# A change to a kernel

A Trainium2 kernel in raw Bass. Each change is traced through the code before it is run; then its result is given, and at the end why.

## The inputs

From the reference program:

~~~python
kernel_name = 'mk_adj_preln_d4_adj_r2_c3cbf2'
~~~

The reference program's inputs, by name, type and shape:

~~~text
x: float32 [64, 128, 256]
adj: float32 [128, 128]
L0_gnn_Wq: float32 [256, 256]
L0_gnn_Wk: float32 [256, 256]
L0_gnn_Wv: float32 [256, 256]
L1_gnn_W: float32 [256, 256]
L1_gnn_a: float32 [512, 1]
L1_gnn_beta: float32 [1]
L2_gnn_weight: float32 [256, 256]
L2_gnn_bias: float32 [256]
L3_gnn_Wq: float32 [256, 256]
L3_gnn_bq: float32 [256]
L3_gnn_Wk: float32 [256, 256]
L3_gnn_bk: float32 [256]
L3_gnn_Wv: float32 [256, 256]
L3_gnn_bv: float32 [256]
L3_gnn_Wo: float32 [256, 256]
L3_gnn_bo: float32 [256]
~~~

## The kernel

This version passes the check below. Parts that the changes do not touch are left out, as marked.

~~~python
from contextlib import ExitStack
import numpy as np
import concourse.bass as bass
from concourse import mybir
F32 = mybir.dt.float32
F32R = mybir.dt.float32r
ALU = mybir.AluOpType
ACT = mybir.ActivationFunctionType
AX_X = mybir.AxisListType.X
def gnn_stack_kernel(nc, x, adj, w):
    GRAPHS, N, D = x.shape
    PAIRS = GRAPHS // 2
    C = D // 128
    HEADS = 8
    HD = D // HEADS
    R = 128 // HD
    EPS = 1e-5
    ALPHA = 0.2
    QSCALE = float(HD) ** -0.5
    out = w["out"]
    assert N == 128 and C == 2 and HD == 32 and GRAPHS % 2 == 0
    with ExitStack() as ctx:
        def sb(name, shape, dt=F32):
            return ctx.enter_context(nc.sbuf_tensor(name, shape, dt))
        def sem(name):
            return ctx.enter_context(nc.semaphore(name))
        bank = [ctx.enter_context(nc.psum_tensor(f"bank{i}", [128, 512], F32)) for i in range(8)]
        xs = sb("xs", [128, GRAPHS, D])
        ident = sb("ident", [128, 128])
        ones = sb("ones", [128, 128])
        adj_sb = sb("adj_sb", [128, N])
        m_qk = [sb(f"m_qk{k}", [128, C, D], F32R) for k in range(2)]
        wv0T = [sb(f"wv0T{k}", [128, C, D], F32R) for k in range(2)]
        w1 = sb("w1", [128, C, D + 2])
        beta = sb("beta", [128, 1])
        nadjT = sb("nadjT", [128, N])
        w2 = [sb(f"w2_{k}", [128, C, D], F32R) for k in range(2)]
        rows = sb("rows", [128, 3, D])
        mbias = sb("mbias", [128, N])
        wq3 = [sb(f"wq3_{k}", [128, C, D], F32R) for k in range(2)]
# ... lines 41 to 52 left out
        xn = sb("xn", [128, 2, D])
        xn2 = sb("xn2", [128, 2, D])
        hT = sb("hT", [128, C, 2, N])
        hTs = [sb(f"hTs{k}", [128, C, 2, N], F32R) for k in range(2)]
        yTs = [[sb(f"yTs{b}{k}", [128, C, 2, N], F32R) for k in range(2)] for b in range(2)]
        tT = sb("tT", [128, C, 2, N])
        val = sb("val", [128, 2, D + 2])
        val1 = sb("val1", [128, 2, D + 2])
        relm = sb("relm", [128, 2, N])
        relsq = sb("relsq", [128, 2, N])
        norm2 = sb("norm2", [128, 2])
        rnorm = sb("rnorm", [128, 2])
        wide = [sb(f"wide{g}", [128, HEADS, N]) for g in range(2)]
        prob = [sb(f"prob{g}", [128, HEADS, N]) for g in range(2)]
# ... lines 67 to 71 left out
        adj_pair = adj_sb[:, :].unsqueeze(1).to_broadcast([128, 2, N])
        mbias_pair = mbias[:, :].unsqueeze(1).to_broadcast([128, 2, N])
        def x_of(p, g):
            return xs[:, bass.ds(2 * p + g, 1), :].rearrange("p a d -> p (a d)")
        def x_pair(p):
            return xs[:, bass.ds(2 * p, 2), :]
        def since(n):
            return max(n, 0) if isinstance(n, int) else n
        def layer_norm_stats(dve, p, dve_step, stats_ready, b=0):
            for g in range(2):
                ins = nc.vector.bn_stats(stats[:, b, g, :], x_of(p, g))
            ins.then_inc(dve_step, 1)
            dve.wait_ge(dve_step, 1)
            dve.wait_ge(dve_step, 2 * p + 1)
            for g in range(2):
                ins = nc.vector.bn_aggr(mv[:, b, g, :], stats[:, b, g, :])
            ins.then_inc(dve_step, 1)
            dve.wait_ge(dve_step, 2 * p + 2)
            nc.vector.tensor_scalar(nmean[:, b, :], mv[:, b, :, 0], -1.0, None, ALU.mult)
            nc.vector.tensor_scalar(vare[:, b, :], mv[:, b, :, 1], EPS, None, ALU.add).then_inc(stats_ready, 1)
        def inverse_root(pool, p, stats_ready, rstd_ready, b=0):
            pool.wait_ge(stats_ready, p + 1)
            nc.gpsimd.tensor_tensor(rstd[:, b, :], vare[:, b, :], mhalf[:, :], ALU.pow).then_inc(rstd_ready, 1)
        def root_and_shift(pool, p, stats_ready, rstd_ready, shift_ready, b=0):
            inverse_root(pool, p, stats_ready, rstd_ready, b)
            pool.wait_ge(rstd_ready, p + 1)
            nc.gpsimd.tensor_tensor(shift[:, b, :], nmean[:, b, :], rstd[:, b, :], ALU.mult).then_inc(shift_ready, 1)
        wld = sem("c_weights_loaded")
        c_id0, c_id1, c_ident, c_ones = sem("c_id0"), sem("c_id1"), sem("c_ident"), sem("c_ones")
# ... lines 101 to 103 left out
        with ExitStack() as cctx:
            wq0 = cctx.enter_context(nc.sbuf_tensor("wq0", [128, C, D], F32))
            wk0 = cctx.enter_context(nc.sbuf_tensor("wk0", [128, C, D], F32))
            wv0 = cctx.enter_context(nc.sbuf_tensor("wv0", [128, C, D], F32))
            w1T = cctx.enter_context(nc.sbuf_tensor("w1T", [128, C, D], F32))
            a12 = cctx.enter_context(nc.sbuf_tensor("a12", [128, 2, C], F32))
            row1 = cctx.enter_context(nc.sbuf_tensor("row1", [1, 3 * D + 2], F32))
            deg = cctx.enter_context(nc.sbuf_tensor("deg", [128, 6], F32))
            adjn = cctx.enter_context(nc.sbuf_tensor("adjn", [128, N], F32))
            raw = [cctx.enter_context(nc.sbuf_tensor(f"raw{k}", [128, C, D], F32)) for k in range(5)]
            with nc.Block() as block:
                @block.sync
                def _(sp):
                    w1_cols = w1[:, :, 0:D]
                    for dst, src in ((wq0, w["L0_gnn_Wq"]), (wk0, w["L0_gnn_Wk"]), (wv0, w["L0_gnn_Wv"]),
                                     (w1_cols, w["L1_gnn_W"]), (raw[0], w["L2_gnn_weight"]),
                                     (raw[1], w["L3_gnn_Wq"]), (raw[2], w["L3_gnn_Wk"]), (raw[3], w["L3_gnn_Wv"]),
                                     (raw[4], w["L3_gnn_Wo"])):
                        sp.dma_start(dst if dst is w1_cols else dst[:, :, :], src.rearrange("(c p) n -> p c n", p=128)).then_inc(wld, 16)
                    sp.dma_start(adj_sb[:, :], adj).then_inc(wld, 16)
                    with nc.allow_non_contiguous_dma("columns of small vectors"):
                        sp.dma_start(a12[:, :, :].rearrange("p k c -> p (k c)"), w["L1_gnn_a"].rearrange("(k p) o -> p (k o)", p=128)).then_inc(wld, 16)
                        sp.dma_start(bq[:, :], w["L3_gnn_bq"].rearrange("(c p) -> p c", p=128)).then_inc(wld, 16)
                        sp.dma_start(bk[:, :], w["L3_gnn_bk"].rearrange("(c p) -> p c", p=128)).then_inc(wld, 16)
                    for k, name in enumerate(("L2_gnn_bias", "L3_gnn_bv", "L3_gnn_bo")):
                        sp.dma_start(row1[0:1, k * D:(k + 1) * D], w[name].rearrange("(o n) -> o n", o=1)).then_inc(wld, 16)
                    sp.dma_start(row1[0:1, 3 * D:3 * D + 1], w["L1_gnn_beta"].rearrange("(o n) -> o n", o=1)).then_inc(wld, 16)
                LOADED = 16 * 17
# ... lines 132 to 135 left out
                def _(pool):
                    nc.gpsimd.memset(ones[:, :], 1.0).then_inc(c_ones, 1)
                    nc.gpsimd.memset(mhalf[:, :], -0.5).then_inc(c_mhalf, 1)
                    nc.gpsimd.memset(ident[:, :], 0.0).then_inc(c_id0, 1)
                    pool.wait_ge(c_id0, 1)
                    nc.gpsimd.affine_select(out=ident[:, :], in_=ident[:, :], compare_op=ALU.not_equal, fill=1.0,
                                            base=0, pattern=[[-1, 128]], channel_multiplier=1).then_inc(c_ident, 1)
                    pool.wait_ge(c_mhalf, 1)
                    pool.wait_ge(c_step, 2)
                    nc.gpsimd.tensor_tensor(deg[:, 4:5], deg[:, 2:3], mhalf[:, 0:1], ALU.pow).then_inc(c_root, 1)
                @block.tensor
                def _(pe):
                    pe.wait_ge(wld, LOADED)
                    pe.wait_ge(c_ones, 1)
                    for d in range(C):
                        for e in range(C):
# ... lines 152 to 172 left out
                    ins.then_inc(c_pe, 1)
                    pe.wait_ge(c_dve, 2)
                    nc.tensor.transpose(bank[6][:, 0:N], adjn[:, :], ident[:, :]).then_inc(c_pe, 1)
                @block.vector
                def _(dve):
                    dve.wait_ge(wld, LOADED)
                    dve.wait_ge(c_pe, 3)
                    nc.vector.tensor_copy(w1T[:, :, :], bank[4][:, :].rearrange("p (c n) -> p c n", c=C)).then_inc(c_dve, 1)
                    nc.vector.tensor_copy(rows[:, 0:2, :], bank[1][:, :].rearrange("p (c n) -> p c n", c=2))
                    nc.vector.tensor_copy(rows[:, 2, :], bank[2][:, 0:D])
                    nc.vector.tensor_copy(beta[:, :], bank[2][:, D:D + 1])
                    nc.vector.tensor_scalar(mbias[:, :], adj_sb[:, :], -1.0, 1e9, ALU.add, ALU.mult)
                    nc.vector.tensor_scalar(bq[:, :], bq[:, :], QSCALE, None, ALU.mult)
                    nc.vector.tensor_reduce(deg[:, 0:1], adj_sb[:, :], AX_X, ALU.add).then_inc(c_step, 1)
                    dve.wait_ge(c_step, 1)
                    nc.vector.tensor_scalar(deg[:, 1:2], deg[:, 0:1], 0.0, None, ALU.is_gt)
                    nc.vector.tensor_scalar(deg[:, 2:3], deg[:, 0:1], float(np.finfo(np.float32).tiny), None,
                                            ALU.max).then_inc(c_step, 1)
                    dve.wait_ge(c_root, 1)
                    nc.vector.tensor_tensor(deg[:, 3:4], deg[:, 1:2], deg[:, 4:5], ALU.mult).then_inc(c_step, 1)
                    dve.wait_ge(c_step, 3)
                    nc.vector.tensor_scalar(adjn[:, :], adj_sb[:, :], deg[:, 3:4], None, ALU.mult).then_inc(c_dve, 1)
                    dve.wait_ge(c_pe, 5)
                    nc.vector.tensor_copy(w1[:, :, D:D + 2], bank[5][:, 0:2 * C].rearrange("p (c k) -> p c k", c=C))
                    nc.vector.tensor_scalar(nadjT[:, :], bank[6][:, 0:N], deg[:, 3:4], None, ALU.mult).then_inc(c_dve, 1)
                    for k, (parts, src) in enumerate(splits):
                        dve.wait_ge(c_high, k + 1)
                        nc.vector.tensor_tensor(parts[1][:, :, :], src, parts[0][:, :, :].bitcast(F32), ALU.subtract)
                    dve.wait_ge(c_dve, 3)
                @block.scalar
                def _(act):
                    act.wait_ge(wld, LOADED)
                    act.wait_ge(c_pe, 3)
                    for parts, src in splits:
                        nc.scalar.copy(parts[0][:, :, :], src).then_inc(c_high, 1)
        def transposes(pe_ps):
            for c in range(C):
# ... lines 210 to 212 left out
            return ins
        def node_product(ps_g, weight, g):
            for c in range(C):
                ins = nc.tensor.matmul(ps_g, hT[:, c, g, :], weight[:, c, :], start=(c == 0), stop=(c == C - 1))
            return ins
        PARTS = ((0, 0), (0, 1), (1, 0))
# ... lines 219 to 235 left out
        xn_ready, tr_done, hT_ready = sem("l0_xn_ready"), sem("l0_tr_done"), sem("l0_hT_ready")
# ... lines 237 to 240 left out
        stats_ready, rstd_ready = sem("l0_stats_ready"), sem("l0_rstd_ready")
        out_done, x_done, dstep = sem("l0_out_done"), sem("l0_x_done"), sem("l0_dve_step")
        HT, TT, VV, RR, NO, OO = bank[0:6]
        with nc.Block() as block:
            @block.sync
            def _(sp):
                sp.dma_start(xs[:, 0:2, :], x[0:2, :, :].rearrange("g n d -> n g d")).then_inc(x_loaded, 16)
                with sp.Fori(1, PAIRS) as p:
                    sp.wait_ge(x_loaded, 16 * p)
                    sp.dma_start(x_pair(p), x[bass.ds(2 * p, 2), :, :].rearrange("g n d -> n g d")).then_inc(x_loaded, 16)
            @block.tensor
            def _(pe):
                def turn(p):
                    pe.wait_ge(xn_ready, p + 1)
                    pe.wait_ge(hT_ready, since(p))
                    transposes(HT).then_inc(tr_done, 1)
# ... lines 257 to 287 left out
                def step(p):
                    t_product(p)
                    turn(p + 1)
                    values(p)
                    relation(p)
                    outputs(p - 1)
# ... lines 294 to 302 left out
            def _(act):
                def relu_high(p):
                    act.wait_ge(tr_done, p + 1)
                    act.wait_ge(v_done, since(p))
                    nc.scalar.activation(hT_high, HT[:, :], ACT.Relu).then_inc(high_ready, 1)
                def relu_T(p):
                    act.wait_ge(low_ready, p + 1)
                    act.wait_ge(rel_done, since(p))
                    nc.scalar.activation(hT_flat, HT[:, :], ACT.Relu).then_inc(hT_ready, 1)
                def copy_t(p):
                    act.wait_ge(t_done, p + 1)
                    nc.scalar.copy(tT[:, :, :, :].rearrange("p c g n -> p (c g n)"), TT[:, :]).then_inc(tT_ready, 1)
                def copy_v(p):
                    act.wait_ge(v_done, p + 1)
                    act.wait_ge(out_done, since(p))
                    nc.scalar.copy(val[:, :, 0:D], VV[:, :].rearrange("p (g n) -> p g n", g=2)).then_inc(v_ready, 1)
                relu_high(0)
                relu_T(0)
                copy_t(0)
                relu_high(1)
                copy_v(0)
                relu_T(1)
                with act.Fori(1, PAIRS - 1) as p:
                    copy_t(p)
                    relu_high(p + 1)
                    copy_v(p)
                    relu_T(p + 1)
                copy_t(PAIRS - 1)
                copy_v(PAIRS - 1)
            @block.gpsimd
            def _(pool):
                def squares(p):
                    pool.wait_ge(relm_ready, p + 1)
                    nc.gpsimd.tensor_tensor(relsq[:, :, :], relm[:, :, :], relm[:, :, :], ALU.mult).then_inc(relsq_ready, 1)
                def inverse_norm(p):
                    pool.wait_ge(n2_ready, p + 1)
                    nc.gpsimd.tensor_tensor(rnorm[:, :], norm2[:, :], mhalf[:, :], ALU.pow).then_inc(rn_ready, 1)
                for p in range(3):
                    inverse_root(pool, p, stats_ready, rstd_ready)
                squares(0)
                with pool.Fori(1, PAIRS - 2) as p:
                    inverse_root(pool, p + 2, stats_ready, rstd_ready)
                    squares(p)
                    inverse_norm(p - 1)
                for p in range(PAIRS - 2, PAIRS):
                    squares(p)
                    inverse_norm(p - 1)
                inverse_norm(PAIRS - 1)
            @block.vector
            def _(dve):
                def statistics(p):
                    dve.wait_ge(x_loaded, 16 * p + 16)
                    layer_norm_stats(dve, p, dstep, stats_ready)
                def normalise(p):
                    dve.wait_ge(rstd_ready, p + 1)
                    dve.wait_ge(tr_done, since(p))
                    for g in range(2):
                        ins = nc.vector.tensor_scalar(xn[:, g, :], x_of(p, g), mv[:, 0, g, 0:1], rstd[:, 0, g:g + 1],
                                                      ALU.subtract, ALU.mult)
                    ins.then_inc(xn_ready, 1)
                def low_part(p):
                    dve.wait_ge(high_ready, p + 1)
                    nc.vector.scalar_tensor_tensor(hT_low, HT[:, :], 0.0, hT_high.bitcast(F32), ALU.max,
                                                   ALU.subtract).then_inc(low_ready, 1)
                def mask(p):
                    dve.wait_ge(rel_done, p + 1)
                    dve.wait_ge(out_done, since(p))
                    nc.vector.tensor_tensor(relm[:, :, :], RR[:, 0:2 * N].rearrange("p (g n) -> p g n", g=2),
                                            adj_pair, ALU.mult).then_inc(relm_ready, 1)
                def copy_norm2(p):
                    dve.wait_ge(out_done, p + 1)
                    nc.vector.tensor_copy(norm2[:, :], NO[:, 0:2]).then_inc(n2_ready, 1)
                def update(p):
                    dve.wait_ge(rn_ready, p + 1)
                    for g in range(2):
                        ins = nc.vector.scalar_tensor_tensor(x_of(p, g), OO[:, g * D:(g + 1) * D], rnorm[:, g:g + 1],
                                                             x_of(p, g), ALU.mult, ALU.add)
                    ins.then_inc(x_done, 1)
                for p in range(2):
                    statistics(p)
                    normalise(p)
                    low_part(p)
                statistics(2)
                normalise(2)
                mask(0)
                with dve.Fori(1, PAIRS - 2) as p:
                    low_part(p + 1)
                    statistics(p + 2)
                    normalise(p + 2)
                    mask(p)
                    copy_norm2(p - 1)
                    update(p - 1)
                for p in range(PAIRS - 2, PAIRS):
                    if p + 1 < PAIRS:
                        low_part(p + 1)
                    mask(p)
                    copy_norm2(p - 1)
                    update(p - 1)
                copy_norm2(PAIRS - 1)
                update(PAIRS - 1)
                dve.wait_ge(x_done, PAIRS)
        xn_ready, tr_done, hT_ready = sem("l1_xn_ready"), sem("l1_tr_done"), sem("l1_hT_ready")
        h_done, val_ready, diag_ready, e_done = sem("l1_h_done"), sem("l1_val_ready"), sem("l1_diag_ready"), sem("l1_e_done")
        e_ready, em_ready, nmax_ready = sem("l1_e_ready"), sem("l1_em_ready"), sem("l1_nmax_ready")
        prob_ready, pt_done, pt_ready, att_done = sem("l1_prob_ready"), sem("l1_pt_done"), sem("l1_pt_ready"), sem("l1_att_done")
        rinv_ready, bh_ready, u_ready, umin_ready = sem("l1_rinv_ready"), sem("l1_bh_ready"), sem("l1_u_ready"), sem("l1_umin_ready")
        eu_ready, elu_ready, x_done, dstep = sem("l1_eu_ready"), sem("l1_elu_ready"), sem("l1_x_done"), sem("l1_dve_step")
        leaky_ready = sem("l1_leaky_ready")
        stats_ready, rstd_ready, shift_ready = sem("l1_stats_ready"), sem("l1_rstd_ready"), sem("l1_shift_ready")
        HT, HG, PT, EE, UU = bank[0], (bank[1], bank[2]), bank[3], bank[4], bank[5]
        valb = [val, val1]
        bh = [wide[b][:, 0:4, :].rearrange("p a n -> p (a n)").rearrange("p (g d) -> p g d", g=2) for b in range(2)]
        u_sb = wide[0][:, 4:8, :].rearrange("p a n -> p (a n)")
        umin = wide[1][:, 4:8, :].rearrange("p a n -> p (a n)")
        eu = prob[0][:, 0:4, :].rearrange("p a n -> p (a n)")
        elu = prob[0][:, 4:8, :].rearrange("p a n -> p (a n)")
        e_sb, em, p1, p1T = (prob[1][:, 2 * k:2 * k + 2, :] for k in range(4))
        diag, el = tT[:, 0, :, :], tT[:, 1, :, :]
        nmax, rsum, rinv = small[:, 0:2], small[:, 2:4], small[:, 4:6]
        with nc.Block() as block:
            @block.tensor
            def _(pe):
                def turn(p):
                    pe.wait_ge(xn_ready, p + 1)
                    transposes(HT).then_inc(tr_done, 1)
                def product(p):
                    pe.wait_ge(hT_ready, p + 1)
                    pe.wait_ge(val_ready, since(p))
                    for g in range(2):
                        ins = node_product(HG[g][:, 0:D + 2], w1, g)
                    ins.then_inc(h_done, 1)
                def turn_prob(p):
                    pe.wait_ge(prob_ready, p + 1)
                    pe.wait_ge(pt_ready, since(p))
                    for g in range(2):
                        ins = nc.tensor.transpose(PT[:, g * N:(g + 1) * N], p1[:, g, :], ident[:, :])
                    ins.then_inc(pt_done, 1)
                def spread(p):
                    pe.wait_ge(diag_ready, p + 1)
                    pe.wait_ge(e_ready, since(p))
                    nc.tensor.matmul(EE[:, 0:2 * N], ones[:, :], diag.rearrange("p g n -> p (g n)"),
                                     start=True, stop=True).then_inc(e_done, 1)
                def attend(p, b):
                    pe.wait_ge(pt_ready, p + 1)
                    pe.wait_ge(u_ready, since(p))
                    for g in range(2):
                        ins = nc.tensor.matmul(UU[:, g * D:(g + 1) * D], p1T[:, g, :], valb[b][:, g, 0:D], start=True, stop=True)
                    ins.then_inc(att_done, 1)
                def step(p, b, first=False, last=False):
                    product(p)
                    if not last:
                        turn(p + 1)
                    if not first:
                        turn_prob(p - 1)
                    spread(p)
                    if not first:
                        attend(p - 1, 1 - b)
                turn(0)
                step(0, 0, first=True)
                step(1, 1)
                with pe.Fori(1, PAIRS // 2 - 1) as j:
                    for b in range(2):
                        step(2 * j + b, b)
                step(PAIRS - 2, 0)
                step(PAIRS - 1, 1, last=True)
                turn_prob(PAIRS - 1)
                attend(PAIRS - 1, 1)
            @block.scalar
            def _(act):
                def normalise(p, b):
                    act.wait_ge(shift_ready, p + 1)
                    act.wait_ge(tr_done, since(p))
                    for g in range(2):
                        ins = nc.scalar.activation(xn[:, g, :], x_of(p, g), ACT.Relu, bias=shift[:, b, g:g + 1],
                                                   scale=rstd[:, b, g:g + 1])
                    ins.then_inc(xn_ready, 1)
                def copy_hT(p):
                    act.wait_ge(tr_done, p + 1)
                    act.wait_ge(h_done, since(p))
                    nc.scalar.copy(hT_flat, HT[:, :]).then_inc(hT_ready, 1)
                def copy_h(p, b):
                    act.wait_ge(h_done, p + 1)
                    act.wait_ge(att_done, since(p - 1))
                    act.wait_ge(bh_ready, since(p - 1))
                    for g in range(2):
                        ins = nc.scalar.copy(valb[b][:, g, :], HG[g][:, 0:D + 2])
                    ins.then_inc(val_ready, 1)
                def add_s1(p, b):
                    act.wait_ge(e_done, p + 1)
                    act.wait_ge(leaky_ready, since(p))
                    for g in range(2):
                        ins = nc.scalar.activation(e_sb[:, g, :], EE[:, g * N:(g + 1) * N], ACT.Identity,
                                                   bias=valb[b][:, g, D:D + 1])
                    ins.then_inc(e_ready, 1)
                def softmax_exp(p):
                    act.wait_ge(nmax_ready, p + 1)
                    act.wait_ge(pt_done, since(p))
                    act.wait_ge(rinv_ready, since(p))
                    for g in range(2):
                        ins = nc.scalar.activation(p1[:, g, :], em[:, g, :], ACT.Exp, bias=nmax[:, g:g + 1],
                                                   accum_out=rsum[:, g:g + 1])
                    ins.then_inc(prob_ready, 1)
                def elu_exp(p):
                    act.wait_ge(umin_ready, p + 1)
                    act.wait_ge(elu_ready, since(p))
                    nc.scalar.activation(eu, umin, ACT.Exp).then_inc(eu_ready, 1)
                def step(p, b, lag=2, last=False, norms=True):
                    if lag >= 2:
                        elu_exp(p - 2)
                    copy_h(p, b)
                    if not last:
                        copy_hT(p + 1)
                    add_s1(p, b)
                    if norms:
                        normalise(p + 2, b)
                    softmax_exp(p)
                normalise(0, 0)
                copy_hT(0)
                normalise(1, 1)
                step(0, 0, lag=0)
                step(1, 1, lag=1)
# ... lines 524 to 528 left out
                step(PAIRS - 2, 0, norms=False)
                step(PAIRS - 1, 1, last=True, norms=False)
                elu_exp(PAIRS - 2)
                elu_exp(PAIRS - 1)
            @block.gpsimd
            def _(pool):
                def diagonal(p, b):
                    pool.wait_ge(val_ready, p + 1)
                    pool.wait_ge(e_done, since(p))
                    for g in range(2):
                        ins = nc.gpsimd.tensor_tensor(diag[:, g, :], ident[:, :], valb[b][:, g, D + 1:D + 2].to_broadcast([128, N]), ALU.mult)
                    ins.then_inc(diag_ready, 1)
                def beta_h(p, b):
                    pool.wait_ge(u_ready, since(p - 1))
                    nc.gpsimd.tensor_tensor(bh[b], valb[b][:, :, 0:D], beta[:, :].unsqueeze(2).to_broadcast([128, 2, D]), ALU.mult).then_inc(bh_ready, 1)
                def add(p):
                    pool.wait_ge(elu_ready, p + 1)
                    nc.gpsimd.tensor_tensor(x_pair(p), x_pair(p), elu.rearrange("p (g d) -> p g d", g=2),
                                            ALU.add).then_inc(x_done, 1)
                def step(p, b, lag=2, norms=True):
                    diagonal(p, b)
                    beta_h(p, b)
                    if norms:
                        root_and_shift(pool, p + 3, stats_ready, rstd_ready, shift_ready, 1 - b)
                    if lag >= 2:
                        add(p - 2)
                for p in range(3):
                    root_and_shift(pool, p, stats_ready, rstd_ready, shift_ready, p % 2)
                step(0, 0, lag=0)
                step(1, 1, lag=1)
                with pool.Fori(1, PAIRS // 2 - 2) as j:
                    for b in range(2):
                        step(2 * j + b, b)
                for p in range(PAIRS - 4, PAIRS):
                    step(p, p % 2, norms=p + 3 < PAIRS)
                add(PAIRS - 2)
                add(PAIRS - 1)
            @block.vector
            def _(dve):
                def norm(p, b):
                    dve.wait_ge(xn_ready, since(p - 1))
                    layer_norm_stats(dve, p, dstep, stats_ready, b)
                def copy_pT(p):
# ... lines 572 to 579 left out
                def mask_max(p):
                    dve.wait_ge(e_ready, p + 1)
                    nc.vector.scalar_tensor_tensor(el, e_sb, ALPHA, e_sb, ALU.mult, ALU.max).then_inc(leaky_ready, 1)
                    dve.wait_ge(leaky_ready, p + 1)
                    dve.wait_ge(prob_ready, since(p))
                    nc.vector.tensor_tensor(em, el, adj_pair, ALU.mult).then_inc(em_ready, 1)
                    dve.wait_ge(em_ready, p + 1)
                    nc.vector.tensor_reduce(nmax, em, AX_X, ALU.max, negate=True).then_inc(nmax_ready, 1)
                def gather(p, b):
                    dve.wait_ge(att_done, p + 1)
# ... lines 590 to 597 left out
                    dve.wait_ge(eu_ready, since(p))
                    nc.vector.tensor_scalar(umin, u_sb, 0.0, None, ALU.min).then_inc(umin_ready, 1)
                def step(p, b, lag=2, norms=True):
                    if lag >= 2:
                        gather(p - 2, b)
                    if norms:
                        norm(p + 3, 1 - b)
                    if lag >= 1:
                        copy_pT(p - 1)
                    if lag >= 2:
                        elu_max(p - 2)
                    mask_max(p)
# ... lines 610 to 626 left out
        xn_ready, yt_done, yt_ready, out_done = sem("l2_xn_ready"), sem("l2_yt_done"), sem("l2_yt_ready"), sem("l2_out_done")
        bias_done, x_done, dstep = sem("l2_bias_done"), sem("l2_x_done"), sem("l2_dve_step")
        stats_ready, rstd_ready, shift_ready = sem("l2_stats_ready"), sem("l2_rstd_ready"), sem("l2_shift_ready")
        high_ready = sem("l2_high_ready")
        YT, OO = bank[0:2], bank[2:4]
# ... lines 632 to 634 left out
        with nc.Block() as block:
            @block.tensor
            def _(pe):
                def gather(p, b):
                    pe.wait_ge(xn_ready, p + 1)
                    pe.wait_ge(yt_ready, since(p - 1))
                    for c in range(C):
                        for g in range(2):
                            ins = nc.tensor.matmul(YT[b][:, (2 * c + g) * N:(2 * c + g + 1) * N],
                                                   xnb[b][:, g, c * 128:(c + 1) * 128], nadjT[:, :], start=True, stop=True)
                    ins.then_inc(yt_done, 1)
                def outputs(p, b):
                    pe.wait_ge(yt_ready, p + 1)
                    pe.wait_ge(x_done, since(p - 1))
                    for g in range(2):
                        ins = split_product(OO[b][:, g * D:(g + 1) * D], lambda k, c: yTs[b][k][:, c, g, :],
                                            lambda k, c: w2[k][:, c, :])
                    ins.then_inc(out_done, 1)
                gather(0, 0)
                for p in range(1, 4):
                    gather(p, p % 2)
                    outputs(p - 1, (p - 1) % 2)
                with pe.Fori(2, PAIRS // 2) as j:
                    for b in range(2):
                        gather(2 * j + b, b)
                        outputs(2 * j + b - 1, 1 - b)
                outputs(PAIRS - 1, 1)
            @block.scalar
            def _(act):
                def normalise(p, b):
                    act.wait_ge(shift_ready, p + 1)
                    act.wait_ge(yt_done, since(p - 1))
                    for g in range(2):
                        ins = nc.scalar.activation(xnb[b][:, g, :], x_of(p, g), ACT.Relu, bias=shift[:, b, g:g + 1],
                                                   scale=rstd[:, b, g:g + 1])
                    ins.then_inc(xn_ready, 1)
                def copy_high(p, b):
                    act.wait_ge(yt_done, p + 1)
                    act.wait_ge(out_done, since(p - 1))
                    nc.scalar.copy(yT_high[b], YT[b][:, :]).then_inc(high_ready, 1)
                normalise(0, 0)
                normalise(1, 1)
                for p in range(2):
                    copy_high(p, p)
                    normalise(p + 2, p)
                with act.Fori(1, PAIRS // 2 - 1) as j:
                    for b in range(2):
                        copy_high(2 * j + b, b)
                        normalise(2 * j + b + 2, b)
                copy_high(PAIRS - 2, 0)
                copy_high(PAIRS - 1, 1)
            @block.gpsimd
            def _(pool):
                def add_bias(p):
                    pool.wait_ge(xn_ready, p + 1)
                    nc.gpsimd.tensor_tensor(x_pair(p), x_pair(p), rows[:, 0:1, :].to_broadcast([128, 2, D]),
                                            ALU.add).then_inc(bias_done, 1)
                for p in range(3):
                    root_and_shift(pool, p, stats_ready, rstd_ready, shift_ready, p % 2)
                add_bias(0)
                root_and_shift(pool, 3, stats_ready, rstd_ready, shift_ready, 1)
                add_bias(1)
                with pool.Fori(2, PAIRS // 2) as j:
                    for b in range(2):
                        root_and_shift(pool, 2 * j + b, stats_ready, rstd_ready, shift_ready, b)
                        add_bias(2 * j + b - 2)
                add_bias(PAIRS - 2)
                add_bias(PAIRS - 1)
            @block.vector
            def _(dve):
                def norm(p, b):
                    dve.wait_ge(xn_ready, since(p - 1))
                    layer_norm_stats(dve, p, dstep, stats_ready, b)
                def low_part(p, b):
                    dve.wait_ge(high_ready, p + 1)
                    nc.vector.tensor_tensor(yT_low[b], YT[b][:, :], yT_high[b].bitcast(F32), ALU.subtract).then_inc(yt_ready, 1)
                def update(p, b):
                    dve.wait_ge(out_done, p + 1)
                    dve.wait_ge(bias_done, p + 1)
                    nc.vector.tensor_tensor(x_pair(p), OO[b][:, :].rearrange("p (g d) -> p g d", g=2), x_pair(p),
                                            ALU.add).then_inc(x_done, 1)
                for p in range(3):
                    norm(p, p % 2)
                low_part(0, 0)
                norm(3, 1)
                low_part(1, 1)
                with dve.Fori(1, PAIRS // 2 - 1) as j:
                    for b in range(2):
                        norm(2 * j + b + 2, b)
                        low_part(2 * j + b, b)
                        update(2 * j + b - 2, b)
                for p in range(PAIRS - 2, PAIRS):
                    low_part(p, p % 2)
                    update(p - 2, p % 2)
                update(PAIRS - 2, 0)
                update(PAIRS - 1, 1)
        xn_ready, tr_done = sem("l3_xn_ready"), sem("l3_tr_done")
        q_done, q_ready, k_done, k_ready = sem("l3_q_done"), sem("l3_q_ready"), sem("l3_k_done"), sem("l3_k_ready")
        v_done, v_ready, s_done, s_masked = sem("l3_v_done"), sem("l3_v_ready"), sem("l3_s_done"), sem("l3_s_masked")
# ... lines 734 to 737 left out
        stats_ready, rstd_ready = sem("l3_stats_ready"), sem("l3_rstd_ready")
        bias_done, dstep, stored = sem("l3_bias_done"), sem("l3_dve_step"), sem("l3_stored")
        SS, PT, OT, TQ = bank[0:4], bank[4:6], bank[6], bank[7]
        VV, KY = PT
# ... lines 742 to 744 left out
        with nc.Block() as block:
            @block.tensor
            def _(pe):
                def turn(p):
                    pe.wait_ge(xn_ready, p + 1)
                    pe.wait_ge(q_ready, since(p))
                    transposes(TQ).then_inc(tr_done, 1)
# ... lines 752 to 768 left out
                def turn_prob(t, g, values, outputs):
                    for half in range(2):
                        pe.wait_ge(prob_ready, 2 * t + half + 1)
                        if half == 0:
                            pe.wait_ge(v_ready, values)
                        else:
                            pe.wait_ge(x_done, outputs)
                        for k in range(4):
                            ins = nc.tensor.transpose(PT[half][:, k * N:(k + 1) * N], prob[g][:, 4 * half + k, :], ident[:, :])
                        ins.then_inc(pt_done, 1)
                def attend(t, g):
                    pe.wait_ge(o_ready, since(t))
                    for half in range(2):
                        pe.wait_ge(pt_ready, 2 * t + half + 1)
                        for r in range(2 * half, 2 * half + 2):
                            for c in range(C):
                                h = c * R + r
                                ins = nc.tensor.matmul(OT[HD * r:HD * (r + 1), c * N:(c + 1) * N],
                                                       val[:, g, HD * h:HD * (h + 1)], probT[:, r * C + c, :], start=True, stop=True)
                    ins.then_inc(o_done, 1)
                def project_o(p):
# ... lines 790 to 793 left out
                    ins.then_inc(y_done, 1)
                def pair(p, first=False, last=False):
                    pe.wait_ge(q_ready, p + 1)
                    pe.wait_ge(k_ready, p + 1)
# ... lines 798 to 830 left out
            def _(act):
                def relu_high(p):
                    act.wait_ge(tr_done, p + 1)
                    act.wait_ge(v_done, since(2 * p))
                    nc.scalar.activation(hT_high, TQ[:, :], ACT.Relu).then_inc(high_ready, 1)
# ... lines 836 to 854 left out
                def copy_o(t, g):
                    act.wait_ge(o_done, t + 1)
                    nc.scalar.copy(oTs[0][:, g, :, :].rearrange("p c n -> p (c n)"), OT[:, 0:D]).then_inc(o_high_ready, 1)
                def pair(p, first=False, last=False):
                    if not first:
                        copy_pT(2 * p - 1)
# ... lines 861 to 882 left out
            def _(pool):
                def add_bias(p):
                    pool.wait_ge(xn_ready, p + 1)
                    nc.gpsimd.tensor_tensor(x_pair(p), x_pair(p), rows[:, 2:3, :].to_broadcast([128, 2, D]),
                                            ALU.add).then_inc(bias_done, 1)
                def divide(t, g, half):
                    pool.wait_ge(rinv_ready, 2 * t + half + 1)
                    heads = slice(4 * half, 4 * half + 4)
                    nc.gpsimd.tensor_tensor(prob[g][:, heads, :], prob[g][:, heads, :],
                                            rinv[g][:, heads].unsqueeze(2).to_broadcast([128, 4, N]),
                                            ALU.mult).then_inc(prob_ready, 1)
                def pair(p, norms=True):
                    add_bias(p)
                    divide(2 * p, 0, 0)
                    divide(2 * p, 0, 1)
                    divide(2 * p + 1, 1, 0)
                    if norms:
                        inverse_root(pool, p + 2, stats_ready, rstd_ready)
                    divide(2 * p + 1, 1, 1)
                inverse_root(pool, 0, stats_ready, rstd_ready)
                inverse_root(pool, 1, stats_ready, rstd_ready)
                with pool.Fori(0, PAIRS - 2) as p:
                    pair(p)
                pair(PAIRS - 2, norms=False)
                pair(PAIRS - 1, norms=False)
            @block.vector
            def _(dve):
                def normalise(p):
                    dve.wait_ge(rstd_ready, p + 1)
                    dve.wait_ge(tr_done, since(p))
                    for g in range(2):
                        ins = nc.vector.tensor_scalar(xn[:, g, :], x_of(p, g), mv[:, 0, g, 0:1], rstd[:, 0, g:g + 1],
                                                      ALU.subtract, ALU.mult)
                    ins.then_inc(xn_ready, 1)
                def copy_k(p):
                    dve.wait_ge(k_done, p + 1)
# ... lines 919 to 922 left out
                def copy_v(t, g):
                    dve.wait_ge(v_done, t + 1)
                    nc.vector.tensor_tensor(val[:, g, 0:D], VV[:, 0:D], rows[:, 1, :], ALU.add).then_inc(v_ready, 1)
                def mask_max(t, g):
                    for half in range(2):
# ... lines 928 to 933 left out
                        nc.vector.tensor_reduce(nmax[g][:, 4 * half:4 * half + 4], wide[g][:, 4 * half:4 * half + 4, :],
                                                AX_X, ALU.max, negate=True).then_inc(nmax_ready, 1)
                def inverse(t, g, half):
                    dve.wait_ge(exp_done, 2 * t + half + 1)
# ... lines 938 to 943 left out
                def low_o(t, g):
                    dve.wait_ge(o_high_ready, t + 1)
                    nc.vector.tensor_tensor(oTs[1][:, g, :, :], OT[:, 0:D].rearrange("p (c n) -> p c n", c=C),
                                            oTs[0][:, g, :, :].bitcast(F32), ALU.subtract).then_inc(o_ready, 1)
                def update(p):
                    dve.wait_ge(y_done, p + 1)
                    dve.wait_ge(bias_done, p + 1)
                    nc.vector.tensor_tensor(x_pair(p), KY[:, :].rearrange("p (g d) -> p g d", g=2), x_pair(p),
                                            ALU.add).then_inc(x_done, 1)
                def pair(p, first=False, last=False, norms=True):
                    mask_max(2 * p, 0)
                    if not first:
# ... lines 956 to 990 left out
            def _(sp):
                with sp.Fori(0, PAIRS) as p:
                    sp.wait_ge(x_done, 1)
                    sp.wait_ge(x_done, p + 1)
                    sp.dma_start(out[bass.ds(2 * p, 2), :, :].rearrange("g n d -> n g d"), x_pair(p)).then_inc(stored, 16)
                sp.wait_ge(stored, 16 * PAIRS)
_INS = ["x", "adj", "L0_gnn_Wq", "L0_gnn_Wk", "L0_gnn_Wv", "L1_gnn_W", "L1_gnn_a", "L1_gnn_beta", "L2_gnn_weight",
        "L2_gnn_bias", "L3_gnn_Wq", "L3_gnn_bq", "L3_gnn_Wk", "L3_gnn_bk", "L3_gnn_Wv", "L3_gnn_bv", "L3_gnn_Wo", "L3_gnn_bo"]
def kernel(**inputs):
# ... lines 1000 to 1005 left out
    for name in _INS:
        a = _np.ascontiguousarray(inputs[name])
        arrays[f"in_{name}_dram"] = a
        aps[name] = nc.dram_tensor(f"in_{name}_dram", a.shape, _mybir.dt.from_np(a.dtype), kind="ExternalInput").ap()
    aps["out"] = nc.dram_tensor("out_0_dram", inputs["x"].shape, _mybir.dt.from_np(_np.dtype("float32")),
# ... lines 1011 to 1015 left out
~~~

## The check

Each version is built for the chip and then run in the instruction-level simulator with its race detector on. The run must end, and the outputs must be finite and agree with the reference within bounds. A version can fail by a data race, a semaphore race, a deadlock, NaN or inf, wrong values, a read of memory that it has not written, or a refusal by the build. The simulator fills memory that was never written with NaN and refuses most reads of bytes that still belong to an earlier tile.

## Change 1, to the kernel above

~~~diff
--- before.py
+++ after.py
@@ -31,7 +31,8 @@
         adj_sb = sb("adj_sb", [128, N])
         m_qk = [sb(f"m_qk{k}", [128, C, D], F32R) for k in range(2)]
         wv0T = [sb(f"wv0T{k}", [128, C, D], F32R) for k in range(2)]
-        w1 = sb("w1", [128, C, D + 2])
+        w1 = sb("w1", [128, C, D + 1])
+        wa2 = sb("wa2", [128, C, N])
         beta = sb("beta", [128, 1])
         nadjT = sb("nadjT", [128, N])
         w2 = [sb(f"w2_{k}", [128, C, D], F32R) for k in range(2)]
@@ -56,8 +57,8 @@
         hTs = [sb(f"hTs{k}", [128, C, 2, N], F32R) for k in range(2)]
         yTs = [[sb(f"yTs{b}{k}", [128, C, 2, N], F32R) for k in range(2)] for b in range(2)]
         tT = sb("tT", [128, C, 2, N])
-        val = sb("val", [128, 2, D + 2])
-        val1 = sb("val1", [128, 2, D + 2])
+        val = sb("val", [128, 2, D + 1])
+        val1 = sb("val1", [128, 2, D + 1])
         relm = sb("relm", [128, 2, N])
         relsq = sb("relsq", [128, 2, N])
         norm2 = sb("norm2", [128, 2])
@@ -77,18 +78,24 @@
             return xs[:, bass.ds(2 * p, 2), :]
         def since(n):
             return max(n, 0) if isinstance(n, int) else n
-        def layer_norm_stats(dve, p, dve_step, stats_ready, b=0):
+        def moments(dve, p, dve_step, b=0):
             for g in range(2):
                 ins = nc.vector.bn_stats(stats[:, b, g, :], x_of(p, g))
             ins.then_inc(dve_step, 1)
+        def mean_variance(dve, p, dve_step, b=0):
             dve.wait_ge(dve_step, 1)
             dve.wait_ge(dve_step, 2 * p + 1)
             for g in range(2):
                 ins = nc.vector.bn_aggr(mv[:, b, g, :], stats[:, b, g, :])
             ins.then_inc(dve_step, 1)
+        def root_argument(dve, p, dve_step, stats_ready, b=0):
             dve.wait_ge(dve_step, 2 * p + 2)
             nc.vector.tensor_scalar(nmean[:, b, :], mv[:, b, :, 0], -1.0, None, ALU.mult)
             nc.vector.tensor_scalar(vare[:, b, :], mv[:, b, :, 1], EPS, None, ALU.add).then_inc(stats_ready, 1)
+        def layer_norm_stats(dve, p, dve_step, stats_ready, b=0):
+            moments(dve, p, dve_step, b)
+            mean_variance(dve, p, dve_step, b)
+            root_argument(dve, p, dve_step, stats_ready, b)
         def inverse_root(pool, p, stats_ready, rstd_ready, b=0):
             pool.wait_ge(stats_ready, p + 1)
             nc.gpsimd.tensor_tensor(rstd[:, b, :], vare[:, b, :], mhalf[:, :], ALU.pow).then_inc(rstd_ready, 1)
@@ -176,6 +183,7 @@
                 @block.vector
                 def _(dve):
                     dve.wait_ge(wld, LOADED)
+                    dve.wait_ge(c_ones, 1)
                     dve.wait_ge(c_pe, 3)
                     nc.vector.tensor_copy(w1T[:, :, :], bank[4][:, :].rearrange("p (c n) -> p c n", c=C)).then_inc(c_dve, 1)
                     nc.vector.tensor_copy(rows[:, 0:2, :], bank[1][:, :].rearrange("p (c n) -> p c n", c=2))
@@ -193,7 +201,9 @@
                     dve.wait_ge(c_step, 3)
                     nc.vector.tensor_scalar(adjn[:, :], adj_sb[:, :], deg[:, 3:4], None, ALU.mult).then_inc(c_dve, 1)
                     dve.wait_ge(c_pe, 5)
-                    nc.vector.tensor_copy(w1[:, :, D:D + 2], bank[5][:, 0:2 * C].rearrange("p (c k) -> p c k", c=C))
+                    nc.vector.tensor_copy(w1[:, :, D:D + 1], bank[5][:, 0:2 * C:2].unsqueeze(2))
+                    for c in range(C):
+                        nc.vector.tensor_scalar(wa2[:, c, :], ones[:, :], bank[5][:, 2 * c + 1:2 * c + 2], None, ALU.mult)
                     nc.vector.tensor_scalar(nadjT[:, :], bank[6][:, 0:N], deg[:, 3:4], None, ALU.mult).then_inc(c_dve, 1)
                     for k, (parts, src) in enumerate(splits):
                         dve.wait_ge(c_high, k + 1)
@@ -325,8 +335,8 @@
                 with act.Fori(1, PAIRS - 1) as p:
                     copy_t(p)
                     relu_high(p + 1)
+                    relu_T(p + 1)
                     copy_v(p)
-                    relu_T(p + 1)
                 copy_t(PAIRS - 1)
                 copy_v(PAIRS - 1)
             @block.gpsimd
@@ -339,12 +349,13 @@
                     nc.gpsimd.tensor_tensor(rnorm[:, :], norm2[:, :], mhalf[:, :], ALU.pow).then_inc(rn_ready, 1)
                 for p in range(3):
                     inverse_root(pool, p, stats_ready, rstd_ready)
+                inverse_root(pool, 3, stats_ready, rstd_ready)
                 squares(0)
-                with pool.Fori(1, PAIRS - 2) as p:
-                    inverse_root(pool, p + 2, stats_ready, rstd_ready)
+                with pool.Fori(1, PAIRS - 3) as p:
                     squares(p)
                     inverse_norm(p - 1)
-                for p in range(PAIRS - 2, PAIRS):
+                    inverse_root(pool, p + 3, stats_ready, rstd_ready)
+                for p in range(PAIRS - 3, PAIRS):
                     squares(p)
                     inverse_norm(p - 1)
                 inverse_norm(PAIRS - 1)
@@ -384,25 +395,28 @@
                     low_part(p)
                 statistics(2)
                 normalise(2)
+                statistics(3)
                 mask(0)
-                with dve.Fori(1, PAIRS - 2) as p:
+                with dve.Fori(1, PAIRS - 3) as p:
                     low_part(p + 1)
-                    statistics(p + 2)
+                    mask(p)
                     normalise(p + 2)
-                    mask(p)
                     copy_norm2(p - 1)
+                    statistics(p + 3)
                     update(p - 1)
-                for p in range(PAIRS - 2, PAIRS):
+                for p in range(PAIRS - 3, PAIRS):
                     if p + 1 < PAIRS:
                         low_part(p + 1)
                     mask(p)
+                    if p + 2 < PAIRS:
+                        normalise(p + 2)
                     copy_norm2(p - 1)
                     update(p - 1)
                 copy_norm2(PAIRS - 1)
                 update(PAIRS - 1)
                 dve.wait_ge(x_done, PAIRS)
         xn_ready, tr_done, hT_ready = sem("l1_xn_ready"), sem("l1_tr_done"), sem("l1_hT_ready")
-        h_done, val_ready, diag_ready, e_done = sem("l1_h_done"), sem("l1_val_ready"), sem("l1_diag_ready"), sem("l1_e_done")
+        h_done, val_ready, e_done = sem("l1_h_done"), sem("l1_val_ready"), sem("l1_e_done")
         e_ready, em_ready, nmax_ready = sem("l1_e_ready"), sem("l1_em_ready"), sem("l1_nmax_ready")
         prob_ready, pt_done, pt_ready, att_done = sem("l1_prob_ready"), sem("l1_pt_done"), sem("l1_pt_ready"), sem("l1_att_done")
         rinv_ready, bh_ready, u_ready, umin_ready = sem("l1_rinv_ready"), sem("l1_bh_ready"), sem("l1_u_ready"), sem("l1_umin_ready")
@@ -417,7 +431,7 @@
         eu = prob[0][:, 0:4, :].rearrange("p a n -> p (a n)")
         elu = prob[0][:, 4:8, :].rearrange("p a n -> p (a n)")
         e_sb, em, p1, p1T = (prob[1][:, 2 * k:2 * k + 2, :] for k in range(4))
-        diag, el = tT[:, 0, :, :], tT[:, 1, :, :]
+        el = tT[:, 1, :, :]
         nmax, rsum, rinv = small[:, 0:2], small[:, 2:4], small[:, 4:6]
         with nc.Block() as block:
             @block.tensor
@@ -429,7 +443,7 @@
                     pe.wait_ge(hT_ready, p + 1)
                     pe.wait_ge(val_ready, since(p))
                     for g in range(2):
-                        ins = node_product(HG[g][:, 0:D + 2], w1, g)
+                        ins = node_product(HG[g][:, 0:D + 1], w1, g)
                     ins.then_inc(h_done, 1)
                 def turn_prob(p):
                     pe.wait_ge(prob_ready, p + 1)
@@ -438,10 +452,11 @@
                         ins = nc.tensor.transpose(PT[:, g * N:(g + 1) * N], p1[:, g, :], ident[:, :])
                     ins.then_inc(pt_done, 1)
                 def spread(p):
-                    pe.wait_ge(diag_ready, p + 1)
                     pe.wait_ge(e_ready, since(p))
-                    nc.tensor.matmul(EE[:, 0:2 * N], ones[:, :], diag.rearrange("p g n -> p (g n)"),
-                                     start=True, stop=True).then_inc(e_done, 1)
+                    for c in range(C):
+                        ins = nc.tensor.matmul(EE[:, 0:2 * N], wa2[:, c, :], hT[:, c, :, :].rearrange("p g n -> p (g n)"),
+                                               start=(c == 0), stop=(c == C - 1))
+                    ins.then_inc(e_done, 1)
                 def attend(p, b):
                     pe.wait_ge(pt_ready, p + 1)
                     pe.wait_ge(u_ready, since(p))
@@ -450,11 +465,11 @@
                     ins.then_inc(att_done, 1)
                 def step(p, b, first=False, last=False):
                     product(p)
-                    if not last:
-                        turn(p + 1)
                     if not first:
                         turn_prob(p - 1)
                     spread(p)
+                    if not last:
+                        turn(p + 1)
                     if not first:
                         attend(p - 1, 1 - b)
                 turn(0)
@@ -478,18 +493,19 @@
                     ins.then_inc(xn_ready, 1)
                 def copy_hT(p):
                     act.wait_ge(tr_done, p + 1)
-                    act.wait_ge(h_done, since(p))
+                    act.wait_ge(e_done, since(p))
                     nc.scalar.copy(hT_flat, HT[:, :]).then_inc(hT_ready, 1)
                 def copy_h(p, b):
                     act.wait_ge(h_done, p + 1)
                     act.wait_ge(att_done, since(p - 1))
                     act.wait_ge(bh_ready, since(p - 1))
                     for g in range(2):
-                        ins = nc.scalar.copy(valb[b][:, g, :], HG[g][:, 0:D + 2])
+                        ins = nc.scalar.copy(valb[b][:, g, :], HG[g][:, 0:D + 1])
                     ins.then_inc(val_ready, 1)
                 def add_s1(p, b):
                     act.wait_ge(e_done, p + 1)
                     act.wait_ge(leaky_ready, since(p))
+                    act.wait_ge(val_ready, p + 1)
                     for g in range(2):
                         ins = nc.scalar.activation(e_sb[:, g, :], EE[:, g * N:(g + 1) * N], ACT.Identity,
                                                    bias=valb[b][:, g, D:D + 1])
@@ -510,9 +526,9 @@
                     if lag >= 2:
                         elu_exp(p - 2)
                     copy_h(p, b)
+                    add_s1(p, b)
                     if not last:
                         copy_hT(p + 1)
-                    add_s1(p, b)
                     if norms:
                         normalise(p + 2, b)
                     softmax_exp(p)
@@ -532,13 +548,8 @@
                 elu_exp(PAIRS - 1)
             @block.gpsimd
             def _(pool):
-                def diagonal(p, b):
+                def beta_h(p, b):
                     pool.wait_ge(val_ready, p + 1)
-                    pool.wait_ge(e_done, since(p))
-                    for g in range(2):
-                        ins = nc.gpsimd.tensor_tensor(diag[:, g, :], ident[:, :], valb[b][:, g, D + 1:D + 2].to_broadcast([128, N]), ALU.mult)
-                    ins.then_inc(diag_ready, 1)
-                def beta_h(p, b):
                     pool.wait_ge(u_ready, since(p - 1))
                     nc.gpsimd.tensor_tensor(bh[b], valb[b][:, :, 0:D], beta[:, :].unsqueeze(2).to_broadcast([128, 2, D]), ALU.mult).then_inc(bh_ready, 1)
                 def add(p):
@@ -546,7 +557,6 @@
                     nc.gpsimd.tensor_tensor(x_pair(p), x_pair(p), elu.rearrange("p (g d) -> p g d", g=2),
                                             ALU.add).then_inc(x_done, 1)
                 def step(p, b, lag=2, norms=True):
-                    diagonal(p, b)
                     beta_h(p, b)
                     if norms:
                         root_and_shift(pool, p + 3, stats_ready, rstd_ready, shift_ready, 1 - b)
@@ -720,9 +730,13 @@
                 low_part(1, 1)
                 with dve.Fori(1, PAIRS // 2 - 1) as j:
                     for b in range(2):
-                        norm(2 * j + b + 2, b)
-                        low_part(2 * j + b, b)
-                        update(2 * j + b - 2, b)
+                        p = 2 * j + b
+                        dve.wait_ge(xn_ready, p + 1)
+                        moments(dve, p + 2, dstep, b)
+                        low_part(p, b)
+                        mean_variance(dve, p + 2, dstep, b)
+                        update(p - 2, b)
+                        root_argument(dve, p + 2, dstep, stats_ready, b)
                 for p in range(PAIRS - 2, PAIRS):
                     low_part(p, p % 2)
                     update(p - 2, p % 2)
~~~

### Trace

1. Hunks in order.
- `w1` narrows to D+1 = 257 columns; new `wa2` is [128, 2, 128] fp32.
- `val`, `val1` narrow to 257 columns.
- `layer_norm_stats` splits into `moments`, `mean_variance`, `root_argument`.
- Constants, vector: a wait on `c_ones`; bank[5] columns 0 and 2 go to `w1[:, :, D]`, columns 1 and 3 into `wa2`.
- Layer 0 scalar: `relu_T(p + 1)` goes before `copy_v(p)`.
- Layer 0 gpsimd and vector: root and statistics run one pair further ahead; `mask` moves up.
- Layer 1: `diag` and `diag_ready` go; `spread` multiplies `wa2` with `hT`; `turn` follows `spread`; `copy_hT` waits on `e_done`; `add_s1` waits on `val_ready` and precedes `copy_hT`.
- Layer 2 vector: the norm pieces interleave with `low_part` and `update`.

2. Constants. The old copy put bank[5] column 2c+k into `w1[:, c, D+k]`. Now `0:2*C:2` gives columns 0 and 2, shape [128,2], unsqueezed to [128,2,1], matching `w1[:, :, D:D + 1]`. Columns 2c+1 scale `ones` into `wa2[:, c, :]`. `ones` comes from gpsimd's memset with `c_ones`, which the vector engine now waits on. The second operand is a PSUM [P,1] pointer scalar; the Trainium skill's PSUM page limits tensor inputs from PSUM to one and says pointer scalars do not count. Here the tensor is in SBUF anyway. `dve.wait_ge(c_pe, 5)` orders the bank reads. The later `nadjT` write on the same FIFO carries the count, and its wait closes the block.

3. Is the new `spread` the same value? Formerly EE[m,n] = sum over k of ones·diag[k,n] = s2[n], with s2 = column D+1 of h·w1. Now EE[m,n] = sum over c and feature of wa2[f,c,m]·hT[f,c,n], again s2[n] for every m. Output is 256 fp32 columns, within one bank, `start` on c=0 and `stop` on c=1. `hT[:, c, :, :]` flattens contiguously. Column D remains s1, the bias in `add_s1`. `HG` takes 257 columns, fitting one bank.

4. Layer 1 data hazards. Does `spread(p)` read a complete hT(p)? `product(p)` on the same queue has waited `hT_ready >= p+1`. Is hT overwritten early? `copy_hT(p+1)` waits `e_done >= p+1`, so spread(p) is complete, and product(p) before it since matmuls complete in program order; `copy_h(p)` on ACT also waited `h_done >= p+1`. EE reuse: `pe.wait_ge(e_ready, since(p))` covers add_s1(p-1). HT reuse by `turn(p+1)`: hT_ready p+1 implies the ACT read of HT ended.

5. The removed `diagonal` held a `val_ready` wait; who loses it? `beta_h` takes it over. `add_s1` formerly reached val through diag and e_done; it now has `act.wait_ge(val_ready, p + 1)`. `attend(p-1)` follows product(p), which waits `val_ready >= p`. The last `attend(PAIRS-1, 1)` follows no product: its `pt_ready >= PAIRS` comes from turn_prob, from `prob_ready`, from softmax_exp, which on ACT stands after add_s1's wait on val_ready PAIRS. That chain orders it. Overwrite of valb[b] by copy_h(p) still waits att_done p-1 and bh_ready p-1, the remaining cross-engine readers. `gather` is partly left out, so its own wait on `bh_ready` is not seen.

6. Layer 1 deadlock, by hand. p=0: PE turn(0), product(0), spread(0), turn(1) needs xn_ready 2, given by normalise(1), which waits tr_done 1. ACT copy_h(0), add_s1(0) needs e_done 1, copy_hT(1) needs tr_done 2, normalise(2), softmax_exp(0). No cycle. Middle p: spread(p) stands behind turn_prob(p-1), needing prob_ready p from ACT step p-1; turn(p+1) needs xn_ready p+2 from normalise(p+1) in ACT step p-1. ACT's elu_exp(p-2) needs attend(p-2), at the end of PE step p-1, whose turn(p) needs normalise(p) from ACT step p-2. DVE norm(p+3) needs xn_ready p+2, also ACT step p-1. Last: no turn, no copy_hT, matching counts.

7. Layer 0 statistics: single-buffered mv, vare and rstd with b=0. Could `statistics(3)` overwrite mv before normalise(2) reads it? Both are on DVE in that order, and `mean_variance(3)` waits for `dve_step` 7, raised by `statistics(3)`'s `bn_stats` behind normalise(2). Could `inverse_root(3)` overwrite rstd under normalise(2)? It waits `stats_ready >= 4`, incremented by an instruction behind normalise(2) on DVE's strict FIFO. vare: normalise(2) waited rstd_ready 3, so root(2) has read it.
Loop p=1: normalise(3) reads mv(3), then statistics(4); pool squares(1), inverse_norm(0), inverse_root(4). Last loop p=PAIRS-4: normalise(PAIRS-2), statistics(PAIRS-1), inverse_root(PAIRS-1). Epilogue p=PAIRS-3: normalise(PAIRS-1). All indices are covered once; the `dve_step` counts stay consecutive. Same-engine reads of mv are covered by dve_step waits and by rstd_ready.

8. Layer 0 cycles. DVE iteration p: mask(p) needs rel_done p+1 and out_done p, both in PE step p. turn(p+1) in that step needs xn_ready p+2, from normalise(p+1) in DVE iteration p-1. normalise(p+2) needs rstd p+3 from pool iteration p-1, behind squares(p-1) and inverse_norm(p-2); their sources, mask(p-1) and copy_norm2(p-2), precede statistics(p+2) in DVE iteration p-1. update(p-1) needs inverse_norm(p-1), behind squares(p), fed by mask(p) and copy_norm2(p-1), both earlier. Prologue: inverse_root(3) precedes squares(0), and statistics(3) precedes mask(0). Consistent.

9. Scalar: relu_T(p+1) before copy_v(p). relu_T needs low_ready p+2 and rel_done p+1. low_part(p+1) is first in DVE iteration p, after high_ready p+2. Would relation(p) need copy_v(p)? The bodies of relation, values and outputs are left out; by the printed waits v_ready of pair p serves outputs(p), in PE step p+1, and reuse of VV in values(p+1). outputs(p-1) needs copy_v(p-1) from the previous ACT trip. No printed cycle. val itself is overwritten only after out_done p.

10. rnorm and norm2: inverse_norm(p) waits n2_ready p+1, raised by copy_norm2(p) after update(p-1) on DVE; copy_norm2(p) stands after update's rn_ready wait. Closed.

11. Layer 2. p=2: wait xn_ready 3, moments(4) into stats[0], low_part(2), then mean_variance waits dve_step 9, update(0), root_argument waits 10. The prologue's four norms gave 8. low_part(2) needs copy_high(2), needing gather(2) with xn_ready 3, already met, and out_done 1. update(0) needs out_done 1 and bias_done 1; pool's add_bias(0) is in its prologue. Generally add_bias(p-2) follows root_and_shift(p), whose stats came in iteration p-2. normalise(p+2) waiting for the later stats stands after copy_high(p) on ACT, so no cycle. nmean and vare reuse is guarded by xn_ready p+1. Last p=PAIRS-3 yields stats PAIRS-1.

12. Space: growth is 1024 bytes less 24 per partition; the total cannot be formed from printed lines.

13. Weighing: no fault survives. The riskiest access is the last attend's read of val1 without diag's wait, closed through prob_ready and pt_ready; next is the single rstd buffer, closed by `stats_ready` behind normalise. Residual doubt lies in hidden bodies of gather, relation and values. The forecast is a pass.

Verdict before the run: it passes the check (chance of passing: 86 in 100).

### Result

The version passed the check.

## Why change 1 passed

A near version failed with a data race:

~~~text
RaceCondition: Single-core race (core 0)
READ(val) without proper synchronization with prior op WRITE(val) which is Activation instruction #141, but this READ is only synchronized with Activation instructions through #138.
Prior Instruction I-866 : ACT TensorCopy wait:S[l1_bh_ready]>=0 out=[dt.float32@val_set:[[514, 128], [1, 257]]] in=[dt.float32@bank1_set:[[512, 128], [1, 257]]] 
Current Instruction I-870 : ACT Activation wait:S[l1_leaky_ready]>=0 out=[dt.float32@prob1_set:[[1024, 128], [1, 128]]] in=[dt.float32@bank4_set:[[512, 128], [1, 128]], dt.float32@val_set+256:[[514, 128], [1, 1]], 1, 0] func=ActivationFunctionType.Identity 
~~~

From that version to this one:

~~~diff
--- before.py
+++ after.py
@@ -506,4 +506,5 @@
                     act.wait_ge(e_done, p + 1)
                     act.wait_ge(leaky_ready, since(p))
+                    act.wait_ge(val_ready, p + 1)
                     for g in range(2):
                         ins = nc.scalar.activation(e_sb[:, g, :], EE[:, g * N:(g + 1) * N], ACT.Identity,
~~~

The change breaks most easily where `add_s1` takes its bias from `valb[b][:, g, D:D + 1]`. `copy_h` writes those bytes on the same scalar engine, and `add_s1` now follows it directly.

Before the change the order came by a detour. `diagonal` waited on `val_ready` at p + 1, `spread` waited on `diag_ready`, and `add_s1` waited on `e_done`. The change removes `diagonal` and its wait in `spread`. The new `spread` reads `wa2` and `hT` only, so `e_done` at p + 1 no longer says that `copy_h(p)` has written `val`; the wait in `product(p)` reaches only `val_ready` at p.

The line that keeps it right is `act.wait_ge(val_ready, p + 1)`; the increment sits on `copy_h`'s second copy.

The near version differs by that line alone. Its message names the pair: I-866, the ACT TensorCopy from bank1 into `val`, and I-870, the Activation reading `val_set+256`. That offset is column D of graph 0, the bias. The write is Activation instruction #141, and the read is synchronized only through #138. The waits printed at 0 and the buffer `val` fit p = 0.

The deciding rule is the message's: queue order does not order a read after a write on one engine. The Trainium skill's VectorE page agrees in kind: with no semaphore, a ScalarE accumulator output used as the next op's `scale` is read stale. Here one instruction lies between each copy and its reader, so the effect on a chip is not run and unclear.

The trace in hindsight. The forecast was right. Step 5 decided it: it asked who lost the wait in `diagonal`, traced the old path "through diag and e_done", and closed `add_s1` with its new `val_ready` wait.

Step 13 ranked the last `attend` as riskiest; the near run shows `add_s1`'s own bias read raced first. The line is what closes `add_s1`'s read; the last `attend` is ordered without it, since `prob_ready` is raised by `softmax_exp` behind `copy_h` on ACT and `pt_ready` follows from it.

One phrase is false: step 9 says "by the printed waits" of layer 0's `v_ready`, but no wait on that semaphore is printed there, so its consumers were inferred from left-out bodies. 

Steps 5 and 9 rested partly on left-out bodies (`gather`, `relation`, `values`, `outputs`), and step 12 on an unformed total. The pass settles those doubts for the checker: no race, cycle or lack of space was found there. It settles nothing about the chip.

To carry over. When a change removes a producer on another engine, list each order its semaphores carried, including one between two instructions of a single engine such as a copy and a later bias read. Check that a wait that covers the copy, direct or through other engines, or an explicit drain replaces it.
